# A change to a kernel

A Trainium2 kernel in raw Bass. Each change is traced through the code before it is run; then its result is given, and at the end why.

## The inputs

From the reference program:

~~~python
kernel_name = 'mk_gps_d1_gnn_r8_de25e9'
~~~

The reference program's inputs, by name, type and shape:

~~~text
x: float32 [2500, 256]
src: int32 [80000]
dst: int32 [80000]
L0_gnn_W_l: float32 [256, 256]
L0_gnn_W_r: float32 [256, 256]
L0_gnn_att: float32 [4, 64]
L0_gnn_bias: float32 [256]
L0_gnn_gamma: float32 [256]
L0_gnn_beta: float32 [256]
L0_mix_W_qk: float32 [2, 256, 256]
L0_mix_b_qk: float32 [2, 256]
L0_mix_W_v: float32 [256, 256]
L0_mix_b_v: float32 [256]
L0_mix_gamma: float32 [256]
L0_mix_beta: float32 [256]
L0_ffn_gate_w: float32 [256, 8]
L0_ffn_gate_b: float32 [8]
L0_ffn_w1: float32 [8, 256, 1024]
L0_ffn_b1: float32 [8, 1024]
L0_ffn_w2: float32 [8, 1024, 256]
L0_ffn_b2: float32 [8, 256]
~~~

## The kernel

This version passes the check below. Parts that the changes do not touch are left out, as marked.

~~~python
from contextlib import ExitStack
import concourse.bass as bass
from concourse import mybir
F32 = mybir.dt.float32
BF16 = mybir.dt.bfloat16
I32 = mybir.dt.int32
I16 = mybir.dt.int16
U32 = mybir.dt.uint32
ALU = mybir.AluOpType
ACT = mybir.ActivationFunctionType
AX = mybir.AxisListType
P = 128
NODES, DIM = 2500, 256
HEADS, HEAD = 4, 64
EDGES = 80000
TILES = -(-NODES // P)
PAD = TILES * P
LAST = NODES - (TILES - 1) * P
GROUPS = EDGES // P
SPAN = 32
PASSES = -(-NODES // SPAN)
SUBS = GROUPS + PASSES
G = 4
QUADS = SUBS // G
RUN = 8
SUBS_RUN = RUN * G
# ... lines 27 to 29 left out
CHUNKS = -(-SUBS // P)
# ... lines 31 to 34 left out
HCOLS = HEAD + 1
ACC = HEADS * HCOLS
PEN = P + 1
ROWS = PEN + 2 * P
# ... lines 39 to 41 left out
EXPERTS, FF = 8, 1024
CAP = -(-5 * NODES // (4 * EXPERTS))
FCH = FF // P
# ... lines 45 to 50 stand in the diff
    eng.sem_inc(m.met, 1)
class Chain:
    def __init__(self, eng, sem, base):
        self.eng, self.sem, self.base, self.n = eng, sem, base, 0
    def step(self, ins, settled=None):
        self.n += 1
        ins.then_inc(self.sem, 1)
        self.eng.wait_ge(self.sem, self.base + self.n)
        if settled:
            settle(self.eng, settled)
def over_tiles(eng, body, count=TILES):
# ... lines 62 to 66 left out
def skewed(eng, turn):
    turn(0, 0, None, None)
    for n in range(1, 4):
        turn(n, n % 2, n - 1, (n - 1) % 2)
    with eng.Fori(2, TILES // 2) as it:
# ... lines 72 to 87 stand in the diff
    return not isinstance(n, int) or n >= 2
def sem_set(nc, ctx, prefix, names):
    sems = {}
    for name in names.split():
        if name[-1] == "*":
            sems[name[:-1]] = [semaphore(nc, ctx, f"{prefix}_{name[:-1]}{i}") for i in range(2)]
        else:
            sems[name] = semaphore(nc, ctx, f"{prefix}_{name}")
    return sems
def semaphore(nc, ctx, name):
    if isinstance(ctx, list):
        ctx.append(nc.alloc_semaphore(name=name))
        return ctx[-1]
    return ctx.enter_context(nc.semaphore(name))
# ... lines 102 to 105 left out
def memory(nc, ctx):
    m = Memory()
    def sb(name, shape, dt=F32):
        return ctx.enter_context(nc.sbuf_tensor(name, shape, dt))
    def dram(name, shape, dt=F32):
        return nc.dram_tensor(name, shape, dt, kind="Internal").ap()
    m.ident = sb("ident", [P, P])
    m.ones = sb("ones", [P, P])
    m.tri = sb("tri", [P, P])
    m.tile_ids = sb("tile_ids", [P, TILES, 2])
    m.expert_row = sb("expert_row", [P, EXPERTS])
    m.x = sb("x_rows", [P, TILES, DIM])
    m.xn = sb("xn_rows", [P, TILES, DIM + 1])
    m.xnt = sb("xnt_rows", [P, TILES, DIM])
    m.att_relu = sb("att_relu", [P, DIM])
# ... lines 121 to 128 stand in the diff
    m.idx = sb("src_cols", [P, SUBS_PAD], I32)
    m.cyclic = sb("cyclic_cols", [P, SUBS_PAD], BF16)
    m.links = sb("links", [1, 4, SUBS_PAD], BF16)
    m.keep = sb("keep_cols", [P, QUADS])
    m.final = sb("final_rows", [P, TILES], I32)
    m.bank = [ctx.enter_context(nc.psum_tensor(f"bank{i}", [P, 512], F32)) for i in range(8)]
    m.bias = sb("gat_bias", [P, DIM])
# ... lines 136 to 140 left out
    m.prepared = ctx.enter_context(nc.semaphore("prepared"))
    m.weights_in = [ctx.enter_context(nc.semaphore(f"weights_in{q}")) for q in range(2)]
    m.met = ctx.enter_context(nc.semaphore("met"))
    m.d_xl = dram("d_xl", (PAD, ROW))
    m.d_xr = dram("d_xr", (PAD, ROW3), BF16)
# ... lines 146 to 153 stand in the diff
        return ctx.enter_context(nc.sbuf_tensor(name, shape, dt))
    m.w_lr = sb("w_lr", [P, 2, 2, ROW])
    m.w_q = sb("w_q", [P, 2, DIM])
    m.w_k = sb("w_k", [P, 2, DIM])
    m.w_v = sb("w_v", [P, 2, DIM])
# ... lines 159 to 165 stand in the diff
    m.w1 = sb("w1_rows", [P, 2, 2, FF])
    m.w2 = sb("w2_rows", [P, 2, FCH, DIM])
    m.b1 = sb("b1_cols", [P, 2, FCH])
    m.b2 = sb("b2_cols", [P, 2, 2])
def prepare(nc, ctx, m, a):
    sb = lambda name, shape, dt=F32: ctx.enter_context(nc.sbuf_tensor(name, shape, dt))
    s = sem_set(nc, m.front, "pre", "weights att ids ident ones chain scaled fill")
    lane = sb("p_lane", [P, P], I32)
    ids = sb("p_ids", [P, TILES, 2], I32)
# ... lines 175 to 178 left out
    with nc.Block() as block:
        @block.sync
        def _(sp):
            full = TILES - 1
            sp.dma_start(m.x[:, 0:full, :], a.x[0:full * P, :].rearrange("(t p) c -> p t c", p=P)).then_inc(s["fill"], 16)
            sp.dma_start(att_raw[:, :], a.att.rearrange("h c -> (h c)").partition_broadcast(P)).then_inc(s["att"], 16)
            for half in range(2):
                rows = slice(half * P, half * P + P)
                sp.dma_start(m.w_lr[:, half, 0, 0:DIM], a.W_l[rows, :]).then_inc(s["weights"], 16)
                sp.dma_start(m.w_lr[:, half, 1, 0:DIM], a.W_r[rows, :]).then_inc(s["weights"], 16)
                sp.dma_start(m.w_q[:, half, :], a.W_qk[0, rows, :]).then_inc(s["weights"], 16)
                sp.dma_start(m.w_k[:, half, :], a.W_qk[1, rows, :]).then_inc(s["weights"], 16)
# ... lines 191 to 208 stand in the diff
            pool.iota(ids[:, :, 0], [[P, TILES]], base=0, channel_multiplier=1).then_inc(s["ids"], 1)
            pool.iota(ids[:, :, 1], [[P, TILES]], base=0, channel_multiplier=0).then_inc(s["ids"], 1)
            pool.iota(eids[:, :], [[1, EXPERTS]], base=0, channel_multiplier=0).then_inc(s["ids"], 1)
            pool.wait_ge(s["ones"], 4)
            pool.affine_select(out=m.ident[:, :], in_=m.ident[:, :], compare_op=ALU.not_equal, fill=1.0, base=0,
                               pattern=[[-1, P]], channel_multiplier=1).then_inc(s["ident"], 1)
            pool.affine_select(out=m.tri[:, :], in_=m.ones[:, :], compare_op=ALU.is_ge, fill=0.0, base=0,
                               pattern=[[1, P]], channel_multiplier=-1).then_inc(s["ident"], 1)
        @block.vector
        def _(dve):
            dve.wait_ge(s["ids"], 4)
            dve.tensor_copy(m.lane_up[:, :], lane[:, :]).then_inc(s["scaled"], 1)
            dve.tensor_copy(m.tile_ids[:, :, :], ids[:, :, :]).then_inc(s["scaled"], 1)
            dve.tensor_copy(m.lane[:, :], ids[:, 0:1, 0]).then_inc(s["scaled"], 1)
            dve.wait_ge(s["scaled"], 2)
            dve.tensor_scalar(m.xn[:, :, DIM], m.tile_ids[:, :, 0], float(NODES), None, ALU.is_lt).then_inc(s["scaled"], 1)
            dve.tensor_copy(m.expert_row[:, :], eids[:, :]).then_inc(s["scaled"], 1)
            dve.wait_ge(s["att"], 16)
            dve.tensor_scalar(att_lin[:, :], att_raw[:, :], 0.2, None, ALU.mult).then_inc(s["scaled"], 1)
            dve.tensor_scalar(m.att_relu[:, :], att_raw[:, :], 0.8, None, ALU.mult).then_inc(s["scaled"], 1)
            dve.wait_ge(s["weights"], 160)
            dve.wait_ge(s["scaled"], 6)
            for half in range(2):
                dve.tensor_tensor(wa[:, half, :], m.w_lr[:, half, 0, 0:DIM], att_lin[:, :], ALU.mult).then_inc(s["chain"], 1)
            for half in range(2):
                dve.wait_ge(s["chain"], half + 1)
                dve.tensor_reduce(m.w_lr[:, half, 0, DIM:ROW], wa[:, half, :].rearrange("p (h c) -> p h c", h=HEADS), AX.X, ALU.add)
def plan(nc, ctx, m, a):
    sb = lambda name, shape, dt=F32: ctx.enter_context(nc.sbuf_tensor(name, shape, dt))
# ... lines 238 to 256 left out
    turn = sb("n_turn", [PASSES, G])
# ... lines 258 to 270 left out
    rows = sb("n_rows", [P, CHUNKS, ROWS])
    held = sb("n_held", [P, 2, CHUNKS + 1])
    up = sb("n_up", [P, P])
    up_first = sb("n_up_first", [P, P])
    down = sb("n_down", [P, P])
# ... lines 276 to 291 left out
    half = 512
# ... lines 293 to 302 left out
    with nc.Block() as block:
        @block.sync
        def _(sp):
            sp.dma_start(ends_i[:, :], a.dst.rearrange("(g e) -> g e", e=P)[:, P - 1:P].rearrange("g e -> e g"),
                         allow_slow_non_contiguous=True).then_inc(s["ends"], 16)
            sp.wait_ge(s["tables"], 1)
            sp.dma_start(m.d_rel.rearrange("(c p) e -> p c e", p=P), rel16[:, :, :]).then_inc(s["stored"], 16)
            sp.wait_ge(s["tables"], 2)
            sp.dma_start(m.d_rows.rearrange("(c p) e -> p c e", p=P), rows[:, :, :]).then_inc(s["stored"], 16)
            sp.wait_ge(s["tables"], 3)
            sp.dma_start(m.links[0:1, :, :].rearrange("o k (c p) -> o (k c) p", p=P), links_t[:, :]).then_inc(s["stored"], 16)
            sp.wait_ge(s["stored"], 48)
        @block.gpsimd
        def _(pool):
# ... lines 317 to 334 left out
        def _(dve):
            ch = Chain(dve, s["chain"], 0)
            dve.wait_ge(s["iotas"], 8)
            dve.tensor_copy(number[:, :], number_i[:, :]).then_inc(s["chain"], 1)
            dve.tensor_scalar(limit[:, :], number_i[:, :], float(SPAN), None, ALU.mult).then_inc(s["chain"], 1)
            dve.tensor_scalar(hit[:, :, :], turn_i[:, :, :], 0.0, None, ALU.is_equal).then_inc(s["chain"], 1)
# ... lines 341 to 344 left out
            dve.tensor_scalar(inner[:, :], end_i[:, :], 0.0, None, ALU.not_equal).then_inc(s["chain"], 1)
            dve.tensor_scalar(quadrant[:, :], m.lane[:, :], float(SPAN), None, ALU.is_ge).then_inc(s["chain"], 1)
            dve.wait_ge(s["ends"], 16)
            dve.tensor_copy(ends[:, :], ends_i[:, :]).then_inc(s["chain"], 1)
            dve.wait_ge(s["chain"], 5)
            dve.tensor_reduce(turn[:, :], hit[:, :, :], AX.X, ALU.add).then_inc(s["chain"], 1)
            dve.tensor_reduce(inner1[:, :], inner[:, :], AX.X, ALU.min).then_inc(s["chain"], 1)
            dve.wait_ge(s["chain"], 7)
            dve.tensor_copy(lanes[:, :, :], turn[:, :].unsqueeze(2).to_broadcast([PASSES, G, SPAN])).then_inc(s["chain"], 1)
# ... lines 354 to 369 left out
            dve.tensor_scalar(row_of[:, :], place[:, :], float(GROUPS - 1), None, ALU.min).then_inc(s["places"], 1)
            dve.wait_ge(s["walkps"], 2)
            dve.tensor_scalar(m.base[:, :], ps_base, float(LAST_BASE), None, ALU.min).then_inc(s["chain"], 1)
# ... lines 373 to 375 left out
            dve.tensor_tensor(m.keep[:, 1:QUADS], held_at[:, 1:QUADS], held_at[:, 0:QUADS - 1], ALU.is_equal).then_inc(s["chain"], 1)
# ... lines 377 to 392 left out
            dve.tensor_copy(src[:, :, :], src_i[:, :, :]).then_inc(s["turned"], 1)
# ... lines 394 to 400 left out
            dve.tensor_tensor(cyc[:, :, :], cyc[:, :, :], inside[:, :, :], ALU.mult).then_inc(s["turned"], 1)
# ... lines 402 to 404 left out
            dve.tensor_tensor(single[:, :], dst[:, :, 0], dst[:, :, P - 1], ALU.is_equal).then_inc(s["chain"], 1)
            ch.n += 1
            dve.tensor_tensor(same[:, 0, :], ps_shift[:, 0, :], dst[:, :, 0], ALU.is_equal).then_inc(s["chain"], 1)
# ... lines 408 to 419 left out
            dve.tensor_tensor(links[:, 0, :], single[:, :], join[:, 0:CHUNKS], ALU.mult).then_inc(s["chain"], 1)
            dve.tensor_copy(links[:, 1, :], join[:, 0:CHUNKS]).then_inc(s["chain"], 1)
            dve.tensor_tensor(links[:, 2, :], single[:, :], goes_on[:, :], ALU.mult).then_inc(s["chain"], 1)
            dve.tensor_copy(links[:, 3, :], goes_on[:, :]).then_inc(s["chain"], 1)
# ... lines 424 to 470 left out
    sb = lambda name, shape, dt=F32: ctx.enter_context(nc.sbuf_tensor(name, shape, dt))
    s = sem_set(nc, m.front, "prj", "var rstd xn xn_kept norm_chain split_chain xtps xt kept right left keysps hi xl rest xr max stored_l* stored_r* neg")
    st = sb("a_st", [P, 6])
# ... lines 474 to 499 left out
            def tile(n, q):
                sp.wait_ge(s["xr"], n + 1)
                settle(sp, m)
                sp.dma_start(m.d_xr[bass.ds(n * P, P), :], xr3[:, q, :]).then_inc(s["stored_r"][q], 16)
# ... lines 504 to 508 left out
        def _(pool):
            pool.memset(neghalf[:, :], -0.5).then_inc(s["neg"], 1)
            pool.wait_ge(s["neg"], 1)
            def turn(lead, ql, lag, qg):
                if lead is not None:
                    pool.wait_ge(s["var"], lead + 1)
                    rstd_pool(pool, rs[:, :], ve[:, :], neghalf[:, :]).then_inc(s["rstd"], 1)
            skewed(pool, turn)
# ... lines 517 to 547 left out
            def tile(n, q, more=True):
                if more:
                    layer_norm(n + 2, q)
                if later(n) or n == 1:
                    key_maximum(n - 1, 1 - q)
                split(n, q)
# ... lines 554 to 612 left out
    sb = lambda name, shape, dt=F32: ctx.enter_context(nc.sbuf_tensor(name, shape, dt))
    s = sem_set(nc, m.front, "lam", "top shiftps shift xt keysps e ctxps ctx turnedps turned chain lam var rstd wqps wq bn mixps mix")
    mx = sb("l_mx", [P, 2])
    shift = sb("l_shift", [1, DIM])
# ... lines 617 to 624 left out
    st = sb("l_st", [P, 2, 6])
# ... lines 626 to 633 left out
        def _(sp):
            sp.wait_ge(m.prepared, m.zero_stored)
        @block.scalar
        def _(act):
            def tile(n, q):
                act.wait_ge(s["keysps"], n + 1)
                if later(n):
                    act.wait_ge(s["ctxps"], n - 1)
                act.activation(e[:, q, :], m.bank[q][:, 0:DIM], ACT.Exp).then_inc(s["e"], 1)
            over_tiles(act, tile)
        @block.gpsimd
        def _(pool):
            def tile(n, q):
                if later(n):
                    pool.wait_ge(s["keysps"], n - 1)
                pool.tensor_copy(xnt[:, q, :], m.xnt[:, bass.ds(n, 1), :].rearrange("p t c -> p (t c)")).then_inc(s["xt"], 1)
            over_tiles(pool, tile)
            pool.memset(neghalf[:, :], -0.5).then_inc(s["rstd"], 1)
            pool.wait_ge(s["rstd"], 1)
            pool.wait_ge(s["var"], 1)
            rstd_pool(pool, rs[:, :], ve[:, :], neghalf[:, :]).then_inc(s["rstd"], 1)
# ... lines 655 to 661 left out
            dve.tensor_tensor(shift[:, :], bk_row[:, :], m.bank[5][0:1, 0:DIM], ALU.subtract).then_inc(s["shift"], 1)
# ... lines 663 to 666 left out
                dve.tensor_copy(ctxt[:, half, :], m.bank[2 + half][:, 0:DIM + 1]).then_inc(s["ctx"], 1)
# ... lines 668 to 670 left out
            dve.tensor_copy(acc[:, :, :].rearrange("p h d -> p (h d)"), m.bank[7][:, :]).then_inc(s["turned"], 1)
# ... lines 672 to 686 left out
                dve.tensor_copy(m.w_mix[:, half, :], m.bank[2 + half][:, 0:DIM]).then_inc(s["mix"], 1)
            dve.tensor_copy(m.b_mix[:, :], m.bank[4][0:1, 0:DIM]).then_inc(s["mix"], 1)
# ... lines 689 to 743 left out
        self.turn, self.slot = turn + slot // RING, slot % RING
        self.k = self.turn * RING + self.slot
        self.at = self.slot % RUN
# ... lines 747 to 757 left out
def over_quads(eng, body, behind=0):
    for slot in range(RING):
        body(Quad(0, slot))
    with eng.Fori(1, TURNS - 1) as turn:
        for slot in range(RING):
            body(Quad(turn, slot))
    for slot in range(RING + behind):
        body(Quad(TURNS - 1, slot))
def attend(nc, ctx, m, a):
    sb = lambda name, shape, dt=F32: ctx.enter_context(nc.sbuf_tensor(name, shape, dt))
    s = sem_set(nc, m.sems, "att", "init idx sel edges summed relu score lin turned run top ends heads fwd bwd carried drop cols raised tops topped diff rr f fac ex prod selt agg old acc rows* links fixed")
    loaded = [m.sems.enter_context(nc.semaphore(f"att_loaded{r}")) for r in range(4)]
    stored = [m.sems.enter_context(nc.semaphore(f"att_stored{r}")) for r in range(4)]
# ... lines 771 to 778 left out
    rows = sb("e_rows", [P, 2, ROWS])
# ... lines 780 to 810 left out
        row = m.links[0:1, kind, bass.ds(o.run * SUBS_RUN, SUBS_RUN)]
        return row.unsqueeze(1).to_broadcast([1, HEADS, SUBS_RUN])
    with nc.Block() as block:
# ... lines 814 to 824 left out
            def load_rows(q):
                p = q.slot // RUN
                if q.since(2 * RUN):
                    sp.wait_ge(s["tops"], q.run - 1)
                    settle(sp, m)
                subs = bass.ds(q.run * SUBS_RUN, SUBS_RUN)
                sp.dma_start(rows[:, p, :], m.d_rows[subs, :].unsqueeze(0).to_broadcast([HEADS, SUBS_RUN, ROWS])).then_inc(s["rows"][p], 16)
            def store(q):
                r = q.slot % 4
                sp.wait_ge(s["acc"], q.k + 1)
                settle(sp, m)
                sp.dma_start(m.d_hist[bass.ds(q.k * P, P), :], flat(acc[:, r, :, :])).then_inc(stored[r], 16)
# ... lines 837 to 1032 left out
        def _(pe):
# ... lines 1034 to 1087 left out
            def quad(q):
                o = q.ago(RUN + q.at)
                at = q.at if o.exists() and q.since(RUN) else None
# ... lines 1091 to 1106 left out
        def _(act):
# ... lines 1108 to 1112 left out
            def weights(q):
# ... lines 1114 to 1119 left out
                for g in range(G):
                    for h in range(HEADS):
                        last = act.activation(prod[:, b, g, h, 0:HEAD], xl[:, q.slot * G + g, h * HEAD:h * HEAD + HEAD], ACT.Copy,
                                              scale=prod[:, b, g, h, HEAD:HCOLS])
# ... lines 1124 to 1137 left out
                if q.since(WEIGH_LAG):
                    weights(q.ago(WEIGH_LAG))
            act.wait_ge(s["init"], 4)
# ... lines 1141 to 1147 stand in the diff
    acc = sb("u_acc", [P, TILES, HEADS, HCOLS])
    den = sb("u_den", [P, 2, 4 * HEADS])
    out = sb("u_out", [P, 2, 4, DIM])
    low = sb("u_low", [P, 2, 4, DIM])
    hid = sb("u_hid", [P, 2, 4, DIM])
    st = sb("u_st", [P, 4, 6])
# ... lines 1154 to 1156 left out
    ve2 = sb("u_ve2", [P, TILES])
    rs1 = sb("u_rs1", [P, TILES])
    rs2 = sb("u_rs2", [P, TILES])
# ... lines 1160 to 1166 stand in the diff
    ex = sb("u_ex", [P, TILES, EXPERTS])
    tot = sb("u_tot", [P, TILES])
    best = sb("u_best", [P, TILES])
    which = sb("u_which", [P, TILES])
    hot = sb("u_hot", [P, TILES, EXPERTS])
    total = sb("u_total", [P, EXPERTS, TILES])
# ... lines 1173 to 1176 left out
    kept = sb("u_kept", [P, TILES])
    at = sb("u_at", [P, TILES])
# ... lines 1179 to 1189 left out
    def mix(n):
        return ps_mix[n // 4 % 2][n % 4 // 2][:, n % 2 * DIM:n % 2 * DIM + DIM]
    with nc.Block() as block:
        @block.sync
# ... lines 1194 to 1203 stand in the diff
                pool.indirect_dma_start(acc[:, n, :, :].rearrange("p h c -> p (h c)"), None, m.d_hist,
                                        bass.IndirectOffsetOnAxis(ap=m.final[:, n:n + 1], axis=0)).then_inc(fetched[n // 4], 16)
            def roots(b, var, ve, rs, done):
                cols = slice(4 * b, 4 * b + 4)
                pool.wait_ge(s[var], b + 1)
                rstd_pool(pool, rs[:, cols], ve[:, cols], neghalf[:, :]).then_inc(s[done], 1)
            for b in range(FOURS + 1):
                if b < FOURS:
# ... lines 1212 to 1222 stand in the diff
            def lows(b):
                q = b % 2
                act.wait_ge(s["out"], b + 1)
                if b >= 2:
                    act.wait_ge(s["hid"], 2 * b - 3)
                act.activation(low[:, q, :, :], out[:, q, :, :], ACT.Relu, scale=-1.0).then_inc(s["neg_part"], 1)
                act.wait_ge(s["neg_part"], b + 1)
                act.activation(low[:, q, :, :], low[:, q, :, :], ACT.Exp, scale=-1.0).then_inc(s["low_e"], 1)
# ... lines 1231 to 1237 stand in the diff
                        act.wait_ge(s["logits"], n - 1)
                    act.copy(normt[:, n % 2, :], ps_t[n % 2][:, 0:DIM]).then_inc(s["normt"], 1)
            for b in range(FOURS + 3):
                if b < FOURS:
# ... lines 1242 to 1247 left out
        def _(dve):
            dve.wait_ge(m.constants, CONSTANTS)
            dve.tensor_tensor(b_row[:, :], m.b_mix[:, :], beta[0:1, :], ALU.add).then_inc(s["row"], 1)
# ... lines 1251 to 1255 left out
                dve.tensor_scalar(den[:, q, :], sums[:, :, HEAD], 1e-16, None, ALU.add).then_inc(s["den"], 1)
# ... lines 1257 to 1268 left out
                dve.scalar_tensor_tensor(out=hid[:, q, :, :], in0=out[:, q, :, :], scalar=0.0, in1=low[:, q, :, :], op0=ALU.max, op1=ALU.add).then_inc(s["hid"], 1)
                dve.wait_ge(s["hid"], 2 * b + 1)
                dve.scalar_tensor_tensor(out=hid[:, q, :, :], in0=hid[:, q, :, :], scalar=-1.0, in1=m.xn[:, tiles, 0:DIM], op0=ALU.add, op1=ALU.add).then_inc(s["hid"], 1)
# ... lines 1272 to 1278 left out
                dve.tensor_scalar(ve1[:, tiles], mv1[:, tiles, 1], LN_EPS, None, ALU.add).then_inc(s["var1"], 1)
            def residual(b):
                q, tiles = b % 2, slice(4 * b, 4 * b + 4)
                for i in range(4):
                    n = 4 * b + i
                    dve.scalar_tensor_tensor(out=hid[:, q, i, :], in0=hid[:, q, i, :], scalar=mv1[:, n, 0:1], in1=gamma[:, :],
                                             op0=ALU.subtract, op1=ALU.mult).then_inc(s["turned"], 1)
                dve.wait_ge(s["rstd1"], b + 1)
                dve.wait_ge(s["mixps"], 4 * b + 4)
# ... lines 1288 to 1298 stand in the diff
                dve.wait_ge(s["aggr2"], 4 * b + 4)
                dve.tensor_scalar(ve2[:, tiles], mv2[:, tiles, 1], LN_EPS, None, ALU.add).then_inc(s["var2"], 1)
            def shifts(b):
                tiles = slice(4 * b, 4 * b + 4)
# ... lines 1303 to 1305 left out
            for b in range(FOURS + 3):
# ... lines 1307 to 1312 left out
                if 1 <= b < FOURS + 1:
                    hidden(b - 1)
            ch = Chain(dve, s["gate_chain"], 0)
# ... lines 1316 to 1321 stand in the diff
            dve.tensor_tensor(lg[:, :, :], by_tile(ps_log), each(mx), ALU.subtract).then_inc(s["gex"], 1)
            dve.wait_ge(s["gexed"], 1)
# ... lines 1324 to 1330 left out
            dve.tensor_tensor(hot[:, :, :], experts_row, each(which), ALU.is_equal).then_inc(s["oh"], 1)
# ... lines 1332 to 1334 left out
            ch.step(dve.tensor_tensor(upto[:, :, :], upto[:, :, :], total[:, :, :], ALU.subtract))
            ch.step(dve.tensor_tensor(pos[:, :, :], by_tile(ps_pos), upto[:, :, :].rearrange("p e n -> p n e"), ALU.add))
            ch.step(dve.tensor_tensor(pos[:, :, :], pos[:, :, :], hot[:, :, :], ALU.mult))
            ch.step(dve.tensor_reduce(posr[:, :], pos[:, :, :], AX.X, ALU.add))
# ... lines 1339 to 1346 stand in the diff
        @block.tensor
        def _(pe):
            pe.wait_ge(s["row"], 1)
# ... lines 1350 to 1383 left out
def load_expert(sp, m, a, e, q):
    one = bass.ds(e, 1)
    sp.dma_start(m.w1[:, q, :, :], a.w1[one].rearrange("e (c p) f -> p (e c) f", p=P)).then_inc(m.weights_in[q], 16)
    sp.dma_start(m.w2[:, q, :, :], a.w2[one].rearrange("e (c p) d -> p (e c) d", p=P)).then_inc(m.weights_in[q], 16)
    sp.dma_start(m.b1[:, q, :], a.b1[one].rearrange("e (c p) -> p (e c)", p=P), allow_slow_non_contiguous=True).then_inc(m.weights_in[q], 16)
# ... lines 1389 to 1568 stand in the diff
def graph_block(nc, x, src, dst, W_l, W_r, att, bias, gamma, beta, W_qk, b_qk, W_v, b_v, mix_gamma, mix_beta,
                gate_w, gate_b, w1, b1, w2, b2, out):
    a = Arrays()
    a.x, a.src, a.dst, a.out = x, src, dst, out
    a.W_l, a.W_r, a.att, a.bias, a.gamma, a.beta = W_l, W_r, att, bias, gamma, beta
    a.W_qk, a.b_qk, a.W_v, a.b_v, a.mix_gamma, a.mix_beta = W_qk, b_qk, W_v, b_v, mix_gamma, mix_beta
    a.gate_w, a.gate_b, a.w1, a.b1, a.w2, a.b2 = gate_w, gate_b, w1, b1, w2, b2
    with ExitStack() as whole:
# ... lines 1577 to 1585 left out
        nc.all_engine_barrier()
        with ExitStack() as buffers:
# ... lines 1588 to 1594 stand in the diff
    import numpy as _np
    import concourse.bacc as _bacc
# ... lines 1597 to 1600 left out
    for name in _INS:
        a = _np.ascontiguousarray(inputs[name])
        arrays[f"in_{name}_dram"] = a
        args.append(nc.dram_tensor(f"in_{name}_dram", a.shape, _mybir.dt.from_np(a.dtype), kind="ExternalInput").ap())
    args.append(nc.dram_tensor("out_0_dram", (NODES, DIM), F32, kind="ExternalOutput").ap())
# ... lines 1606 to 1608 left out
~~~

## The check

Each version is built for the chip and then run in the instruction-level simulator with its race detector on. The run must end, and the outputs must be finite and agree with the reference within bounds. A version can fail by a data race, a semaphore race, a deadlock, NaN or inf, wrong values, a read of memory that it has not written, or a refusal by the build. The simulator fills memory that was never written with NaN and refuses most reads of bytes that still belong to an earlier tile.

## Change 1, to the kernel above

~~~diff
--- before.py
+++ after.py
@@ -45,6 +45,9 @@
 CT = -(-CAP // 4)
 CTS = [CT, CT, CT, CAP - 3 * CT]
 TRASH = EXPERTS * CAP
+HEAD_COLS = DIM + 4
+PACK = HEAD_COLS + DIM
+ZERO_ROWS = 8
 LN_EPS = 1e-5
 CONSTANTS = 16 * 16
 def settle(eng, m):
@@ -72,16 +75,6 @@
         turn(it * 2, 0, it * 2 - 1, 1)
         turn(it * 2 + 1, 1, it * 2, 0)
     turn(None, None, TILES - 1, (TILES - 1) % 2)
-def over_fours(eng, body, tail=0):
-    for n in range(4):
-        body(n, n)
-    with eng.Fori(1, TILES // 4 - tail) as it:
-        for r in range(4):
-            body(it * 4 + r, r)
-    for n in range(TILES - 4 * tail, TILES):
-        body(n, n % 4)
-def turns(n, r):
-    return n // 4 if isinstance(n, int) else (n - r) // 4
 def uses(n, q):
     return n // 2 if isinstance(n, int) else (n - q) // 2
 def later(n):
@@ -121,8 +114,6 @@
     m.key_max = sb("key_max", [P, 2, TILES])
     m.w_mix = sb("w_mix", [P, 2, DIM])
     m.b_mix = sb("b_mix", [1, DIM])
-    m.slot = sb("slot", [P, TILES], I32)
-    m.share = sb("share", [P, TILES])
     m.lane = sb("lane", [P, 1])
     m.lane_up = sb("lane_up", [P, P], BF16)
     m.base = sb("xr_base", [1, QUADS], I32)
@@ -146,8 +137,7 @@
     m.d_rel = dram("d_rel", (SUBS_PAD, P), BF16)
     m.d_rows = dram("d_rows", (SUBS_PAD, ROWS))
     m.d_hist = dram("d_hist", (QUADS * P, ACC))
-    m.d_in = dram("d_in", (TRASH + PAD, DIM))
-    m.d_out = dram("d_out", (TRASH, DIM))
+    m.d_in = dram("d_in", (TRASH + PAD, PACK))
     return m
 def front_memory(nc, ctx, m):
     def sb(name, shape, dt=F32):
@@ -159,7 +149,7 @@
     m.bv = sb("b_v", [P, DIM])
     m.bk_row = sb("b_k_row", [1, DIM])
     m.cols = sb("lambda_cols", [P, 2, 4])
-    m.zero = sb("zero", [P, 2048])
+    m.zero = sb("zero", [P, ZERO_ROWS, HEAD_COLS])
 def back_memory(nc, ctx, m):
     def sb(name, shape, dt=F32):
         return ctx.enter_context(nc.sbuf_tensor(name, shape, dt))
@@ -191,18 +181,17 @@
                 sp.dma_start(m.w_v[:, half, :], a.W_v[rows, :]).then_inc(s["weights"], 16)
             sp.wait_ge(s["ones"], 4)
             sp.dma_start(m.x[0:LAST, full, :], a.x[full * P:NODES, :]).then_inc(s["fill"], 16)
-            total = TRASH * DIM
-            m.zero_stored = 16 * -(-total // (P * 2048))
-            for lo in range(0, total, P * 2048):
-                n = min(P * 2048, total - lo) // 2048
-                sp.dma_start(m.d_in.rearrange("r c -> (r c)")[lo:lo + n * 2048].rearrange("(p c) -> p c", c=2048),
-                             m.zero[0:n, :]).then_inc(m.prepared, 16)
+            m.zero_stored = 16 * -(-TRASH // (P * ZERO_ROWS))
+            for lo in range(0, TRASH, P * ZERO_ROWS):
+                n = min(P * ZERO_ROWS, TRASH - lo) // ZERO_ROWS
+                sp.dma_start(m.d_in[lo:lo + n * ZERO_ROWS, 0:HEAD_COLS].rearrange("(p r) c -> p r c", r=ZERO_ROWS),
+                             m.zero[0:n, :, :]).then_inc(m.prepared, 16)
             sp.wait_ge(s["weights"], 160)
             sp.wait_ge(s["fill"], 32)
         @block.gpsimd
         def _(pool):
             pool.memset(m.x[:, TILES - 1, :], 0.0).then_inc(s["ones"], 1)
-            pool.memset(m.zero[:, :], 0.0).then_inc(s["ones"], 1)
+            pool.memset(m.zero[:, :, :], 0.0).then_inc(s["ones"], 1)
             pool.memset(m.ones[:, :], 1.0).then_inc(s["ones"], 1)
             pool.memset(m.ident[:, :], 0.0).then_inc(s["ones"], 1)
             pool.iota(lane[:, :], [[1, P]], base=1, channel_multiplier=0).then_inc(s["ids"], 1)
@@ -1141,7 +1130,7 @@
             over_quads(act, quad, behind=WEIGH_LAG)
 def node_update(nc, ctx, m, a):
     sb = lambda name, shape, dt=F32: ctx.enter_context(nc.sbuf_tensor(name, shape, dt))
-    s = sem_set(nc, m.sems, "upd", "init row den share out neg_part low_e mixps hid stats1 aggr1 var1 rstd1 turned x1 stats2 aggr2 var2 rstd2 shift norm normps normt logits gex gexed oh posps gate_chain placed scattered")
+    s = sem_set(nc, m.sems, "upd", "init row den share out neg_part low_e mixps hid stats1 aggr1 var1 rstd1 turned x1 stats2 aggr2 var2 rstd2 shift norm normps normt logits gex gexed oh posps gate_chain packed placed kept scattered")
     fetched = [m.sems.enter_context(nc.semaphore(f"upd_fetched{b}")) for b in range(TILES // 4)]
     bias, gamma, beta, gate_w, gate_b = m.bias, m.gamma, m.beta, m.gate_w, m.gate_b
     FOURS = TILES // 4
@@ -1160,7 +1149,9 @@
     shift = sb("u_shift", [P, TILES])
     neghalf = sb("u_neghalf", [P, 4])
     b_row = sb("u_b_row", [1, DIM])
-    norms = sb("u_norms", [P, TILES, DIM])
+    pack = sb("u_pack", [P, TILES, PACK])
+    norms = pack[:, :, 0:DIM]
+    x1 = pack[:, :, HEAD_COLS:PACK]
     normt = sb("u_normt", [P, 2, DIM])
     mx = sb("u_mx", [P, TILES])
     lg = sb("u_lg", [P, TILES, EXPERTS])
@@ -1194,10 +1185,19 @@
         def _(sp):
             for e in range(2):
                 load_expert(sp, m, a, e, e)
+            for b in range(FOURS):
+                sp.wait_ge(s["x1"], 4 * b + 4)
+                if b < FOURS - 1:
+                    sp.dma_start(a.out[4 * b * P:(4 * b + 4) * P, :].rearrange("(t p) c -> p t c", p=P), x1[:, 4 * b:4 * b + 4, :]).then_inc(s["kept"], 16)
+            full = TILES - 1
+            sp.dma_start(a.out[4 * (FOURS - 1) * P:full * P, :].rearrange("(t p) c -> p t c", p=P), x1[:, 4 * (FOURS - 1):full, :]).then_inc(s["kept"], 16)
+            sp.dma_start(a.out[full * P:NODES, :], x1[0:LAST, full, :]).then_inc(s["kept"], 16)
+            sp.wait_ge(s["kept"], 16 * (FOURS + 1))
         @block.gpsimd
         def _(pool):
             pool.memset(neghalf[:, :], -0.5).then_inc(s["init"], 1)
             pool.memset(go_on[:, :, :], 1.0).then_inc(s["init"], 1)
+            pool.memset(pack[:, :, DIM + 2:HEAD_COLS], 0.0).then_inc(s["packed"], 1)
             pool.wait_ge(s["init"], 2)
             pool.memset(go_on[:, :, 0:1], 0.0).then_inc(s["init"], 1)
             for n in range(TILES):
@@ -1212,11 +1212,12 @@
                     roots(b, "var1", ve1, rs1, "rstd1")
                 if b >= 1:
                     roots(b - 1, "var2", ve2, rs2, "rstd2")
+            pool.wait_ge(s["packed"], 3)
             pool.wait_ge(s["placed"], 1)
             pool.wait_ge(s["norm"], TILES)
             for n in range(TILES):
                 pool.indirect_dma_start(m.d_in, bass.IndirectOffsetOnAxis(ap=place_all[:, n:n + 1], axis=0),
-                                        norms[:, n, :], None).then_inc(s["scattered"], 16)
+                                        pack[:, n, :], None).then_inc(s["scattered"], 16)
             pool.wait_ge(s["scattered"], 16 * TILES)
         @block.scalar
         def _(act):
@@ -1231,7 +1232,7 @@
             def normals(b):
                 act.wait_ge(s["shift"], b + 1)
                 for n in range(4 * b, 4 * b + 4):
-                    act.activation(norms[:, n, :], m.x[:, n, :], ACT.Identity, bias=shift[:, n:n + 1], scale=rs2[:, n:n + 1]).then_inc(s["norm"], 1)
+                    act.activation(norms[:, n, :], x1[:, n, :], ACT.Identity, bias=shift[:, n:n + 1], scale=rs2[:, n:n + 1]).then_inc(s["norm"], 1)
                 for n in range(4 * b, 4 * b + 4):
                     act.wait_ge(s["normps"], n + 1)
                     if n >= 2:
@@ -1288,11 +1289,11 @@
                 for i in range(4):
                     n = 4 * b + i
                     dve.wait_ge(s["turned"], n + 1)
-                    dve.scalar_tensor_tensor(out=m.x[:, n, :], in0=hid[:, q, i, :], scalar=rs1[:, n:n + 1], in1=mix(n),
+                    dve.scalar_tensor_tensor(out=x1[:, n, :], in0=hid[:, q, i, :], scalar=rs1[:, n:n + 1], in1=mix(n),
                                              op0=ALU.mult, op1=ALU.add).then_inc(s["x1"], 1)
                 for i in range(4):
                     dve.wait_ge(s["x1"], 4 * b + i + 1)
-                    dve.bn_stats(st[:, i, :], m.x[:, 4 * b + i, :]).then_inc(s["stats2"], 1)
+                    dve.bn_stats(st[:, i, :], x1[:, 4 * b + i, :]).then_inc(s["stats2"], 1)
                 for i in range(4):
                     dve.wait_ge(s["stats2"], 4 * b + i + 1)
                     dve.bn_aggr(mv2[:, 4 * b + i, :], st[:, i, :]).then_inc(s["aggr2"], 1)
@@ -1316,6 +1317,7 @@
             each = lambda t: t[:, :].unsqueeze(2).to_broadcast([P, TILES, EXPERTS])
             experts_row = m.expert_row[:, :].unsqueeze(1).to_broadcast([P, TILES, EXPERTS])
             by_tile = lambda t: t.rearrange("p (n e) -> p n e", n=TILES)
+            dve.tensor_scalar(pack[:, :, DIM], m.tile_ids[:, :, 0], 1.0, None, ALU.add).then_inc(s["packed"], 1)
             ch.step(dve.tensor_scalar(trash[:, :], m.tile_ids[:, :, 0], float(TRASH), None, ALU.add))
             dve.wait_ge(s["logits"], TILES)
             ch.step(dve.tensor_reduce(mx[:, :], by_tile(ps_log), AX.X, ALU.max))
@@ -1339,8 +1341,7 @@
             ch.step(dve.tensor_scalar(kept[:, :], posr[:, :], float(CAP), None, ALU.is_le))
             ch.step(dve.tensor_scalar(at[:, :], posr[:, :], float(CAP), -1.0, ALU.min, ALU.add))
             ch.step(dve.scalar_tensor_tensor(out=at[:, :], in0=which[:, :], scalar=float(CAP), in1=at[:, :], op0=ALU.mult, op1=ALU.add))
-            ch.step(dve.tensor_copy(m.slot[:, :], at[:, :]))
-            dve.tensor_tensor(m.share[:, :], best[:, :], kept[:, :], ALU.mult)
+            dve.tensor_tensor(pack[:, :, DIM + 1], best[:, :], kept[:, :], ALU.mult).then_inc(s["packed"], 1)
             ch.step(dve.tensor_tensor(at[:, :], at[:, :], trash[:, :], ALU.subtract))
             ch.step(dve.tensor_tensor(at[:, :], at[:, :], kept[:, :], ALU.mult))
             dve.tensor_tensor(place_all[:, :], at[:, :], trash[:, :], ALU.add).then_inc(s["placed"], 1)
@@ -1389,180 +1390,165 @@
     sp.dma_start(m.b2[:, q, :], a.b2[one].rearrange("e (c p) -> p (e c)", p=P), allow_slow_non_contiguous=True).then_inc(m.weights_in[q], 16)
 def experts(nc, ctx, m, a):
     sb = lambda name, shape, dt=F32: ctx.enter_context(nc.sbuf_tensor(name, shape, dt))
-    s = sem_set(nc, m.sems, "exp", "rows* rowst rowsb up hid down y yt yb stored*")
+    s = sem_set(nc, m.sems, "exp", "rows* blank free index rowst rowsb up hid down y yt shared tested mended out stored*")
     w1, w2, b1, b2 = m.w1, m.w2, m.b1, m.b2
-    rows = sb("f_rows", [P, 2, 4, DIM])
-    rowst = sb("f_rowst", [P, 2, CAP])
+    rows = sb("f_rows", [P, 2, 4, PACK])
+    token = sb("f_token", [P, 2, 4])
+    index = sb("f_index", [P, 2, 4], I32)
+    rowst = sb("f_rowst", [P, 2, 2, CAP])
     hid = sb("f_hid", [P, FCH, CAP])
-    yt = sb("f_yt", [P, 2, CAP])
-    y = sb("f_y", [P, 2, 4, DIM])
+    yt = sb("f_yt", [P, 2, 4 * CT])
+    ys = sb("f_ys", [P, 4, DIM])
+    bad = sb("f_bad", [P, 3, 4, DIM], I32)
+    subst = sb("f_subst", [P, 3, 2, DIM])
+    out = sb("f_out", [P, 2, 4, DIM])
+    HUGE = 3.4028234663852886e38
     WL = 16 * 4
-    def over_experts(eng, body):
-        body(0, 0, 0)
-        body(1, 1, 0)
-        with eng.Fori(1, EXPERTS // 2) as it:
-            body(it * 2, 0, it)
-            body(it * 2 + 1, 1, it)
     with nc.Block() as block:
         @block.sync
         def _(sp):
-            def store(e, q):
-                for j, n in enumerate(CTS):
-                    sp.wait_ge(s["yb"], e * 4 + j + 1)
-                    settle(sp, m)
-                    sp.dma_start(m.d_out[bass.ds(e * CAP + j * CT, n), :], y[0:n, q, j, :]).then_inc(s["stored"][q], 16)
-            def expert(e, q, turn):
-                if later(e):
-                    sp.wait_ge(s["y"], (e - 1) * 2)
-                    settle(sp, m)
-                    load_expert(sp, m, a, e, q)
-                for j, n in enumerate(CTS):
-                    sp.dma_start(rows[0:n, q, j, :], m.d_in[bass.ds(e * CAP + j * CT, n), :]).then_inc(s["rows"][q], 16)
-                if later(e):
-                    store(e - 2, q)
-            over_experts(sp, expert)
-            for e in (EXPERTS - 2, EXPERTS - 1):
-                store(e, e % 2)
+            def load_rows(e):
+                q = e % 2
+                if e >= 2:
+                    sp.wait_ge(s["out"], (e - 1) * 2)
+                for j in range(4):
+                    lo = e * CAP + j * CT
+                    sp.dma_start(rows[0:CT, q, j, :], m.d_in[lo:lo + CT, :]).then_inc(s["rows"][q], 16)
+            load_rows(0)
+            load_rows(1)
+            for e in range(2, EXPERTS):
+                sp.wait_ge(s["y"], (e - 1) * 2)
+                load_expert(sp, m, a, e, e % 2)
+                load_rows(e)
             for q in range(2):
                 sp.wait_ge(s["stored"][q], 64 * (EXPERTS // 2))
+        @block.gpsimd
+        def _(pool):
+            pool.memset(yt[:, :, CAP:4 * CT], 0.0).then_inc(s["blank"], 1)
+            for i, value in enumerate((0.0, 1e4, -1e4)):
+                pool.memset(subst[:, i, :, :], value).then_inc(s["blank"], 1)
+            for e in range(EXPERTS):
+                q = e % 2
+                pool.wait_ge(s["index"], 2 * e + 2)
+                for j, n in enumerate(CTS):
+                    if j % 2 == 0:
+                        pool.wait_ge(s["out"], 2 * e + j // 2 + 1)
+                    pool.indirect_dma_start(a.out, bass.IndirectOffsetOnAxis(ap=index[0:n, q, j:j + 1], axis=0), out[0:n, q, j, :], None,
+                                            bounds_check=NODES - 1, oob_is_err=False).then_inc(s["stored"][q], 16)
         @block.tensor
         def _(pe):
-            def expert(e, q, turn):
-                pe.wait_ge(s["rows"][q], (turn + 1) * 64)
-                if later(e) or e >= 1:
-                    pe.wait_ge(s["y"], e * 2)
+            def turn_rows(e):
+                q = e % 2
+                pe.wait_ge(s["rows"][q], (e // 2 + 1) * 64)
+                if e >= 1:
                     pe.wait_ge(s["rowsb"], e * 2)
                 for half in range(2):
                     for j, n in enumerate(CTS):
                         last = pe.transpose(m.bank[half][:, j * CT:j * CT + n], rows[0:n, q, j, half * P:half * P + P], m.ident[0:n, 0:n])
                     last.then_inc(s["rowst"], 1)
-                pe.wait_ge(m.weights_in[q], (turn + 1) * WL)
+            def widen(e):
+                q = e % 2
+                pe.wait_ge(m.weights_in[q], (e // 2 + 1) * WL)
                 pe.wait_ge(s["rowsb"], e * 2 + 2)
                 for f in range(FCH):
-                    if not (isinstance(e, int) and e == 0 and f < 2):
+                    if e >= 1 or f >= 2:
                         pe.wait_ge(s["hid"], e * FCH + f - 1)
                     for half in range(2):
-                        last = pe.matmul(m.bank[2 + f % 2][:, 0:CAP], w1[:, q, half, f * P:f * P + P], rowst[:, half, :],
+                        last = pe.matmul(m.bank[2 + f % 2][:, 0:CAP], w1[:, q, half, f * P:f * P + P], rowst[:, q, half, :],
                                          start=(half == 0), stop=(half == 1))
                     last.then_inc(s["up"], 1)
-                for out in range(2):
+            def narrow(e):
+                q = e % 2
+                for to in range(2):
+                    if e >= 1:
+                        pe.wait_ge(s["y"], 2 * e - 1 + to)
                     for f in range(FCH):
-                        pe.wait_ge(s["hid"], e * FCH + f + 1)
-                        last = pe.matmul(m.bank[4 + out][:, 0:CAP], w2[:, q, f, out * P:out * P + P], hid[:, f, :],
+                        if to == 0:
+                            pe.wait_ge(s["hid"], e * FCH + f + 1)
+                        last = pe.matmul(m.bank[4 + to][:, 0:CAP], w2[:, q, f, to * P:to * P + P], hid[:, f, :],
                                          start=(f == 0), stop=(f == FCH - 1))
                     last.then_inc(s["down"], 1)
+            def turn_back(e):
                 pe.wait_ge(s["y"], e * 2 + 2)
-                for j, n in enumerate(CTS):
-                    if j % 2 == 0 and not (isinstance(e, int) and e == 0):
-                        pe.wait_ge(s["yb"], e * 4)
-                    for out in range(2):
-                        last = pe.transpose(m.bank[6 + j // 2][0:n, (j % 2) * DIM + out * P:(j % 2) * DIM + out * P + P],
-                                            yt[:, out, j * CT:j * CT + n], m.ident[:, :])
+                for j in range(4):
+                    if j % 2 == 0 and e >= 1:
+                        pe.wait_ge(s["shared"], 2 * e - 1 + j // 2)
+                    for to in range(2):
+                        last = pe.transpose(m.bank[6 + j // 2][0:CT, (j % 2) * DIM + to * P:(j % 2) * DIM + to * P + P],
+                                            yt[:, to, j * CT:j * CT + CT], m.ident[:, :])
                     last.then_inc(s["yt"], 1)
-            over_experts(pe, expert)
+            pe.wait_ge(s["blank"], 1)
+            turn_rows(0)
+            for e in range(EXPERTS):
+                widen(e)
+                if e >= 1:
+                    turn_back(e - 1)
+                if e + 1 < EXPERTS:
+                    turn_rows(e + 1)
+                narrow(e)
+            turn_back(EXPERTS - 1)
         @block.scalar
         def _(act):
-            def expert(e, q, turn):
+            def keep_rows(e):
                 for half in range(2):
                     act.wait_ge(s["rowst"], e * 2 + 1 + half)
-                    act.copy(rowst[:, half, :], m.bank[half][:, 0:CAP]).then_inc(s["rowsb"], 1)
-                act.wait_ge(m.weights_in[q], (turn + 1) * WL)
+                    act.copy(rowst[:, e % 2, half, :], m.bank[half][:, 0:CAP]).then_inc(s["rowsb"], 1)
+            keep_rows(0)
+            for e in range(EXPERTS):
+                q = e % 2
+                act.wait_ge(m.weights_in[q], (e // 2 + 1) * WL)
                 for f in range(FCH):
                     act.wait_ge(s["up"], e * FCH + f + 1)
                     act.activation(hid[:, f, :], m.bank[2 + f % 2][:, 0:CAP], ACT.Relu, bias=b1[:, q, f:f + 1]).then_inc(s["hid"], 1)
-                for out in range(2):
-                    act.wait_ge(s["down"], e * 2 + out + 1)
-                    if later(e) or e >= 1:
+                if e + 1 < EXPERTS:
+                    keep_rows(e + 1)
+                for to in range(2):
+                    act.wait_ge(s["down"], e * 2 + to + 1)
+                    if e >= 1:
                         act.wait_ge(s["yt"], e * 4)
-                    act.activation(yt[:, out, :], m.bank[4 + out][:, 0:CAP], ACT.Identity, bias=b2[:, q, out:out + 1]).then_inc(s["y"], 1)
-            over_experts(act, expert)
+                    act.activation(yt[:, to, 0:CAP], m.bank[4 + to][:, 0:CAP], ACT.Identity, bias=b2[:, q, to:to + 1]).then_inc(s["y"], 1)
         @block.vector
         def _(dve):
-            def expert(e, q, turn):
-                if later(e):
-                    dve.wait_ge(s["stored"][q], turn * 64)
-                for j, n in enumerate(CTS):
-                    dve.wait_ge(s["yt"], e * 4 + j // 2 * 2 + 2)
-                    dve.tensor_copy(y[0:n, q, j, :], m.bank[6 + j // 2][0:n, (j % 2) * DIM:(j % 2) * DIM + DIM]).then_inc(s["yb"], 1)
-            over_experts(dve, expert)
-def combine(nc, ctx, m, a):
-    sb = lambda name, shape, dt=F32: ctx.enter_context(nc.sbuf_tensor(name, shape, dt))
-    s = sem_set(nc, m.sems, "cmb", "init places gated chain out stored*")
-    slot = [sb(f"c_slot{r}", [P, 1], I32) for r in range(4)]
-    y = [sb(f"c_y{r}", [P, DIM]) for r in range(4)]
-    fetched = [m.sems.enter_context(nc.semaphore(f"cmb_fetched{r}")) for r in range(4)]
-    ys = sb("c_ys", [P, 2, 2, DIM])
-    bad = sb("c_bad", [P, 3, 2, DIM], I32)
-    subst = sb("c_subst", [P, 3, 2, DIM])
-    out = sb("c_out", [P, 2, 2, DIM])
-    HUGE = 3.4028234663852886e38
-    CH = 5
-    PAIRS = TILES // 2
-    def over_pairs(eng, body):
-        body(0, 0)
-        body(1, 1)
-        with eng.Fori(1, PAIRS // 2 - 1) as it:
-            body(it * 2, 0)
-            body(it * 2 + 1, 1)
-        body(PAIRS - 2, 0)
-        body(PAIRS - 1, 1)
-    with nc.Block() as block:
-        @block.gpsimd
-        def _(pool):
-            for i, value in enumerate((0.0, 1e4, -1e4)):
-                pool.memset(subst[:, i, :, :], value).then_inc(s["init"], 1)
-            def tile(n, r):
-                if not isinstance(n, int) or n >= 4:
-                    pool.wait_ge(fetched[r], turns(n, r) * 16)
-                pool.tensor_copy(slot[r][:, :], m.slot[:, bass.ds(n, 1)]).then_inc(s["places"], 1)
-                pool.wait_ge(s["places"], n + 1)
-                if not isinstance(n, int) or n >= 4:
-                    pool.wait_ge(s["gated"], n - 3)
-                settle(pool, m)
-                pool.indirect_dma_start(y[r][:, :], None, m.d_out, bass.IndirectOffsetOnAxis(ap=slot[r][:, 0:1], axis=0)).then_inc(fetched[r], 16)
-            over_fours(pool, tile)
-        @block.vector
-        def _(dve):
-            dve.wait_ge(s["init"], 3)
-            def pair(t, q):
-                ch = Chain(dve, s["chain"], t * CH)
-                one = ys[:, q, :, :]
-                dve.wait_ge(s["gated"], t * 2 + 2)
-                dve.tensor_tensor(bad[:, 0, :, :], one, one, ALU.not_equal)
-                dve.tensor_scalar(bad[:, 1, :, :], one, HUGE, None, ALU.is_gt).then_inc(s["chain"], 1)
-                dve.tensor_scalar(bad[:, 2, :, :], one, -HUGE, None, ALU.is_lt).then_inc(s["chain"], 1)
-                ch.n = 2
-                dve.wait_ge(s["chain"], t * CH + 2)
+            def tokens(e):
+                q = e % 2
+                dve.wait_ge(s["rows"][q], (e // 2 + 1) * 64)
+                if e >= 2:
+                    dve.wait_ge(s["stored"][q], e // 2 * 64)
+                ids = rows[0:CT, q, :, DIM]
+                dve.tensor_scalar(token[0:CT, q, :], ids, 0.0, float(4 * PAD), ALU.is_equal, ALU.mult).then_inc(s["index"], 1)
+                dve.wait_ge(s["index"], 2 * e + 1)
+                dve.scalar_tensor_tensor(out=index[0:CT, q, :], in0=token[0:CT, q, :], scalar=-1.0, in1=ids,
+                                         op0=ALU.add, op1=ALU.add).then_inc(s["index"], 1)
+            def results(e, i):
+                q, two, k = e % 2, slice(2 * i, 2 * i + 2), 2 * e + i
+                one, flaw = ys[0:CT, two, :], bad[0:CT, :, two, :]
+                dve.wait_ge(s["yt"], e * 4 + 2 * i + 2)
+                if e >= 1:
+                    dve.wait_ge(s["out"], k - 1)
+                dve.tensor_tensor(one, m.bank[6 + i][0:CT, :].rearrange("p (j c) -> p j c", j=2),
+                                  rows[0:CT, q, two, DIM + 1:DIM + 2].to_broadcast([CT, 2, DIM]), ALU.mult).then_inc(s["shared"], 1)
+                dve.wait_ge(s["shared"], k + 1)
+                dve.tensor_tensor(flaw[:, 0, :, :], one, one, ALU.not_equal).then_inc(s["tested"], 1)
+                dve.tensor_scalar(flaw[:, 1, :, :], one, HUGE, None, ALU.is_gt).then_inc(s["tested"], 1)
+                dve.tensor_scalar(flaw[:, 2, :, :], one, -HUGE, None, ALU.is_lt).then_inc(s["tested"], 1)
+                dve.wait_ge(s["tested"], 3 * k + 3)
                 settle(dve, m)
-                for i in range(3):
-                    ch.step(dve.copy_predicated(one, bad[:, i, :, :], subst[:, i, :, :]), settled=m if i < 2 else None)
-                if later(t):
-                    dve.wait_ge(s["stored"][q], uses(t, q) * 16)
-                dve.tensor_tensor(out[:, q, :, :], one, m.x[:, bass.ds(t * 2, 2), :], ALU.add).then_inc(s["out"], 2)
-                assert ch.n == CH
-            over_pairs(dve, pair)
-        @block.scalar
-        def _(act):
-            def tile(n, r):
-                act.wait_ge(fetched[r], (turns(n, r) + 1) * 16)
-                if not isinstance(n, int) or n >= 4:
-                    act.wait_ge(s["out"], n - 2 - r % 2)
-                act.activation(ys[:, r // 2, r % 2, :], y[r][:, :], ACT.Copy, scale=m.share[:, bass.ds(n, 1)]).then_inc(s["gated"], 1)
-            over_fours(act, tile)
-        @block.sync
-        def _(sp):
-            def pair(t, q):
-                sp.wait_ge(s["out"], t * 2 + 2)
-                settle(sp, m)
-                if isinstance(t, int) and t == PAIRS - 1:
-                    lo = t * 2 * P
-                    sp.dma_start(a.out[lo:lo + P, :], out[:, q, 0, :]).then_inc(s["stored"][q], 16)
-                    sp.dma_start(a.out[lo + P:NODES, :], out[0:LAST, q, 1, :]).then_inc(s["stored"][q], 16)
-                else:
-                    sp.dma_start(a.out[bass.ds(t * 2 * P, 2 * P), :].rearrange("(t p) c -> p t c", p=P), out[:, q, :, :]).then_inc(s["stored"][q], 16)
-            over_pairs(sp, pair)
-            sp.wait_ge(s["stored"][0], 16 * (PAIRS // 2))
-            sp.wait_ge(s["stored"][1], 16 * (PAIRS // 2 + 1))
+                for p in range(3):
+                    dve.copy_predicated(one, flaw[:, p, :, :], subst[0:CT, p, :, :]).then_inc(s["mended"], 1)
+                    dve.wait_ge(s["mended"], 3 * k + p + 1)
+                    if p < 2:
+                        settle(dve, m)
+                if e >= 2:
+                    dve.wait_ge(s["stored"][q], e // 2 * 64)
+                dve.tensor_tensor(out[0:CT, q, two, :], one, rows[0:CT, q, two, HEAD_COLS:PACK], ALU.add).then_inc(s["out"], 1)
+            dve.wait_ge(s["blank"], 4)
+            for e in range(EXPERTS):
+                tokens(e)
+                if e >= 1:
+                    results(e - 1, 0)
+                    results(e - 1, 1)
+            for i in range(2):
+                results(EXPERTS - 1, i)
 _INS = ["x", "src", "dst", "L0_gnn_W_l", "L0_gnn_W_r", "L0_gnn_att", "L0_gnn_bias", "L0_gnn_gamma", "L0_gnn_beta",
         "L0_mix_W_qk", "L0_mix_b_qk", "L0_mix_W_v", "L0_mix_b_v", "L0_mix_gamma", "L0_mix_beta", "L0_ffn_gate_w",
         "L0_ffn_gate_b", "L0_ffn_w1", "L0_ffn_b1", "L0_ffn_w2", "L0_ffn_b2"]
@@ -1588,7 +1574,7 @@
             attend(nc, buffers, m, a)
         with ExitStack() as back:
             back_memory(nc, back, m)
-            for stage in (node_update, experts, combine):
+            for stage in (node_update, experts):
                 with ExitStack() as buffers:
                     stage(nc, buffers, m, a)
 def kernel(**inputs):
~~~

### Trace

1. Hunks in order.
   - Constants: HEAD_COLS=260, PACK=516, ZERO_ROWS=8.
   - `over_fours`, `turns`, `m.slot`, `m.share` and `d_out` go. `d_in` becomes (5688, 516).
   - `m.zero` becomes [P, 8, 260], and the zero fill covers columns 0:260 only.
   - node_update: `norms` and `x1` become views of `u_pack`. Semaphores `packed` and `kept` are new. sync stores x1 to `a.out`. Id and share go to columns 256 and 257.
   - experts: rewritten with four engines plus a gpsimd scatter into `a.out`. Banks 0 to 7 are used.
   - combine goes.

2. Zero fill. CAP=391, CT=98, CTS=[98,98,98,97], TRASH=3128. Blocks start at 0, 1024, 2048 and 3072, and the last has n=56//8=7, so 56 rows end at 3128. Four DMAs give 64, which equals `zero_stored`. The count agrees.

3. Space in node_update, in bytes.
   - Shared memory: x 20480, xn 20560, xnt 20480, links 6144, idx 3072 and the smaller visible ones come to about 81056 (SUBS_PAD taken as 768).
   - The omitted gamma, beta and gate tensors are plausibly about 2144. Back memory is 32848. Together: 116048.
   - Stage: acc 20800, out/low/hid 24576, pack 41280, normt 2048, b_row 1024, and gate tensors and small columns about 6200. Together: about 95900.
   - The total is about 211950, plus a few hundred of padding, against about 208 KiB. It fits by under 1 KiB on this estimate. Some declarations are omitted, so the margin cannot be fixed exactly.

4. Who writes pack before the scatter? Columns 258 and 259 come from the gpsimd memset (`packed` 1). Column 256 comes from vector (`packed` +1), and column 257 from `best*kept` (+1). gpsimd waits for `packed` 3, `placed` 1 and `norm` 20. The x1 columns precede norm: bn_stats waits x1, then aggr2, var2, shift, norm. All 516 columns of a scattered row are written.

5. sync stores of x1. For b=0..3 they wait 4, 8, 12, 16 and issue one DMA each. b=4 waits 20, then tiles 16..18 and the 68-row tail are stored. That is six increments, 96, equal to 16*(5+1). The wait ends the sync block before experts overwrites `a.out`.

6. Indices in experts. The id is node+1. An empty slot has id 0, token 10240, index 10239, above 2499, so it is skipped. Padding nodes give 2500..2559, also skipped. Node 0 gives 1-1=0. Two-input vector operands both start at partition 0. A dropped node is never scattered from an expert row and keeps x1 in `a.out`, matching share 0.

7. PSUM reuse, first, middle and last trips.
   - e=0: `widen(0)` f=2 waits hid 1 before bank 2 is reused. e=1: f=0 waits hid 7, f=1 waits 8. These are the right readers.
   - `narrow(1)` waits y 1 for bank 4 and y 2 for bank 5.
   - `turn_back(1)` waits shared 1 for bank 6 and shared 2 for bank 7. Vector reads bank 6 only at yt 2, 6, and so on, after both its tiles have been turned.
   - `turn_back(7)` waits shared 13 and 14, supplied by results of expert 6. Writer and reader never share a bank at once.

8. Does scalar overwrite hid while `narrow(e-1)` reads it? hid of e waits `up` 8e+1, raised by a matmul after `narrow(e-1)` in program order. The Trainium skill, "TensorE: Matmul & The Clock Gate", says matmuls complete in program order. rowst has two buffers. `keep_rows(e+1)` waits rowst 2e+3, issued after `widen(e)`, so the reads by `widen(e-1)` are past. yt is rewritten only at yt 4e. Column 391 of yt comes from the memset, and tensor waits blank 1.

9. Is there a cycle?
   - PE for e=1: widen(1), turn_back(0), turn_rows(2), narrow(1).
   - turn_rows(2) needs the rows of 2; sync loads them at out 2, made by results(0), which need yt 4 from turn_back(0). That comes earlier on PE.
   - Vector sits in tokens(1), then results(0), then tokens(2). tokens(2) needs stored 64 from gpsimd, whose waits are index 2 and out 2.
   - Scalar y of expert 1 waits yt 4, available.
   - sync's weights of e=2 wait y 2. e=7 follows the same pattern: y 12, out 12, stored 192. No engine waits on something behind itself.

10. Buffers on vector. Results k wait out k-1, so ys and bad of k-2 are finished. Each predicated copy is followed by a wait for mended 3k+p+1. `out` and `index` of slot q wait stored e//2*64, four scatters of 16 each. Final stored is 256 per slot, equal to 64*4. Row buffers are reloaded only at out (e-1)*2, after the last reader.

11. Which bytes do the row loads read? `rows[0:CT]` for j=3 reads 98 rows from e*391+294, one past the expert. For e<7 that row is the next expert's first. For e=7 it is row 3128, the trash row of node 0, normally unwritten. Also, in every empty slot columns 260:516 were never zeroed.

12. Where do those values go? The PE transposes only 0:n rows and columns 0:256, so no unwritten value reaches a matmul. In empty slots the final add gives ys + NaN into `out`, and the scatter skips that row by index 10239. Partition 97 of j=3 is outside `0:97` in both index and out. For e=7 its id comparison and integer conversion take NaN, also unused. So the output stays finite. The remaining exposure is a check that objects to the unwritten DRAM bytes themselves, or to NaN in the intermediate add. The Trainium skill does not say how unwritten HBM reads are judged.

13. Weighing. Counts, banks and buffers close, and the space estimate closes narrowly. The riskiest new access is the load of the unwritten x1 columns of `d_in`. The `bounds_check=NODES - 1` skip and the `0:n` slices keep its NaN out of `a.out`. The forecast leans to a pass, with that read as the chief doubt.

Verdict before the run: it passes the check (chance of passing: 62 in 100).

### Result

The version produced NaN or inf.

~~~text
NonfiniteError: d_in has 25088 nan elements, 49.6124031007752%
~~~

## Trying a fix

Steps 11 and 12 found this fault. The message's 25088 NaN elements are 98 times 256, the unzeroed columns 260:516 of one `d_in` load, and 49.6124 percent of 98 times 516. Full-width zeroing is needed, also over row 3128, which expert 7's last load reads.

~~~diff
--- before.py
+++ after.py
@@ -48,5 +48,6 @@
 HEAD_COLS = DIM + 4
 PACK = HEAD_COLS + DIM
-ZERO_ROWS = 8
+ZERO_ROWS = 4
+ZEROED = TRASH + ZERO_ROWS
 LN_EPS = 1e-5
 CONSTANTS = 16 * 16
@@ -150,5 +151,5 @@
     m.bk_row = sb("b_k_row", [1, DIM])
     m.cols = sb("lambda_cols", [P, 2, 4])
-    m.zero = sb("zero", [P, ZERO_ROWS, HEAD_COLS])
+    m.zero = sb("zero", [P, ZERO_ROWS, PACK])
 def back_memory(nc, ctx, m):
     def sb(name, shape, dt=F32):
@@ -182,8 +183,8 @@
             sp.wait_ge(s["ones"], 4)
             sp.dma_start(m.x[0:LAST, full, :], a.x[full * P:NODES, :]).then_inc(s["fill"], 16)
-            m.zero_stored = 16 * -(-TRASH // (P * ZERO_ROWS))
-            for lo in range(0, TRASH, P * ZERO_ROWS):
-                n = min(P * ZERO_ROWS, TRASH - lo) // ZERO_ROWS
-                sp.dma_start(m.d_in[lo:lo + n * ZERO_ROWS, 0:HEAD_COLS].rearrange("(p r) c -> p r c", r=ZERO_ROWS),
+            m.zero_stored = 16 * -(-ZEROED // (P * ZERO_ROWS))
+            for lo in range(0, ZEROED, P * ZERO_ROWS):
+                n = min(P * ZERO_ROWS, ZEROED - lo) // ZERO_ROWS
+                sp.dma_start(m.d_in[lo:lo + n * ZERO_ROWS, :].rearrange("(p r) c -> p r c", r=ZERO_ROWS),
                              m.zero[0:n, :, :]).then_inc(m.prepared, 16)
             sp.wait_ge(s["weights"], 160)
~~~

Rows 0 to 3131 are now zero in all 516 columns, so every row load reads written bytes. `m.zero` takes 8256 bytes per partition against 8320, so space does not grow. The fill becomes seven DMAs, the last with 15 partitions, and `zero_stored` becomes 112. The main risks are a left-out line that relies on a count of 64, and a later fault that the stopped run hid. Chance of passing: 85 in 100.

The patched version passed the check.

The run confirms that full-width zeroing ends the failure, with seven fill DMAs and `zero_stored` at 112; it was not run on a chip. The patch cures the unwritten read. It gives up the narrow fill of 260 columns. The extra rows from 3128 on were not tested apart, so the run does not show that they were needed; by the code, expert 7's last load reads row 3128. Loading only `0:n` would leave partition 97 unwritten for vector's `0:CT` reads.

## Why change 1 failed

The rule comes from the check's statement: memory never written holds NaN, and a version can fail by a read of it, as this DMA load of `d_in` did. It applies at the load, whatever becomes of the values. Before the change, the fill covered all `DIM` columns of the slots and the loads took `rows[0:n, q, j, :]`. Judged by the code, only the checker objects (chip not run): no stale value reaches a row that the scatter stores.

The trace in hindsight. Step 11 found both reads: the columns of empty slots that were never zeroed, and row 3128. Step 12's "So the output stays finite" holds for `a.out` by the code, but it does not answer the check. The step left the load as a "remaining exposure", although the check's own text lists a read of unwritten memory as a failure. That decides the matter at the load, before any add or scatter.

Step 13 then ranked the read as a doubt, though empty slots make it certain. The scatter moves PAD = 2560 rows, padding included, so of the EXPERTS·CAP = 3128 slots at least 568 stay empty whatever the routing.

Row 3128 is unwritten in all its columns unless node 0 is dropped; the patched version fills it. Steps 4 and 6 hold: a scattered row is complete, and an empty slot's index is skipped. Step 3's sum remains an estimate.

To carry over. When a change widens a DRAM row or a load's row count, compare the columns and rows that the initial fill writes with those every load reads, for slots that no scatter fills. Under this check, showing that the loaded values are later discarded does not close an unwritten read.
